# A change to a kernel

A Trainium2 kernel in Tile. Each change is traced through the code before it is run; then its result is given, and at the end why.

## The inputs

From the reference program:

~~~python
kernel_name = 'mk_adj_resnorm_d2_adj_512_56dca3'
def setup_inputs(seed: int = 0):
    np.random.seed(seed)
    _w = jnp.asarray
    def _rec_inputs():
        import jax
        import jax.numpy as jnp
        _gk = jax.random.key(seed)
        x = -0.0003929 + 0.9999 * jax.random.normal(jax.random.fold_in(_gk, 1), (64, 256, 512), jnp.float32)
        _a = jax.random.bernoulli(jax.random.fold_in(_gk, 2), 0.03125, (64, 256, 256))
        _a = jnp.logical_or(_a, jnp.swapaxes(_a, -1, -2))
        _a = jnp.logical_or(_a, jnp.eye(256, dtype=bool))
        _af = _a.astype(jnp.float32)
        _af = _af * jax.random.uniform(jax.random.fold_in(_gk, 3), (64, 256, 256), jnp.float32, 0.05, 1)
        adj = _af
        return x, adj
    x, adj = _rec_inputs()
    def _L0_gnn_setup():
        import jax, jax.numpy as jnp
        import numpy as np
        EPS = 1e-06
        key = jax.random.key(seed)
        k1, k2, k3 = jax.random.split(key, 3)
        B, N, F, O = (8, 4096, 512, 512)
        x = jax.random.normal(k1, (B, N, F), dtype=jnp.float32)
        adj = jax.random.uniform(k2, (B, N, N), dtype=jnp.float32)
        W = jax.random.normal(k3, (O, 2 * F), dtype=jnp.float32) * (1.0 / np.sqrt(2 * F))
        return {'x': x, 'adj': adj, 'W': W}
    _L0_gnn_all = _L0_gnn_setup()
    _L0_gnn_in = {k: v for k, v in _L0_gnn_all.items() if k in ('W', )}
    del _L0_gnn_all
    def _L1_gnn_setup():
        import jax, jax.numpy as jnp
        import numpy as np
        EMBED_DIM = 512
        NUM_HEADS = 8
        HEAD_DIM = EMBED_DIM // NUM_HEADS
        SCALE = HEAD_DIM ** (-0.5)
        B, S = (16, 1024)
        key = jax.random.key(seed)
        ks = jax.random.split(key, 12)
        init = lambda k, shape: jax.random.normal(k, shape, dtype=jnp.float32) * EMBED_DIM ** (-0.5)
        return {'x': jax.random.normal(ks[0], (B, S, EMBED_DIM), dtype=jnp.float32), 'adj_matrix': jax.random.uniform(ks[1], (B, S, S), dtype=jnp.float32), 'bond_matrix': jax.random.uniform(ks[2], (B, S, S), dtype=jnp.float32), 'Wq': init(ks[3], (EMBED_DIM, EMBED_DIM)), 'bq': jnp.zeros((EMBED_DIM,), jnp.float32), 'Wk': init(ks[4], (EMBED_DIM, EMBED_DIM)), 'bk': jnp.zeros((EMBED_DIM,), jnp.float32), 'Wv': init(ks[5], (EMBED_DIM, EMBED_DIM)), 'bv': jnp.zeros((EMBED_DIM,), jnp.float32), 'Wo': init(ks[6], (EMBED_DIM, EMBED_DIM)), 'bo': jnp.zeros((EMBED_DIM,), jnp.float32), 'seq_len': S}
    _L1_gnn_all = _L1_gnn_setup()
    _L1_gnn_in = {k: v for k, v in _L1_gnn_all.items() if k in ('Wq', 'bq', 'Wk', 'bk', 'Wv', 'bv', 'Wo', 'bo', )}
    del _L1_gnn_all
    return {
        "x": x,
        "adj": adj,
        "L0_gnn_W": _L0_gnn_in["W"],
        "L1_gnn_Wq": _L1_gnn_in["Wq"],
        "L1_gnn_bq": _L1_gnn_in["bq"],
        "L1_gnn_Wk": _L1_gnn_in["Wk"],
        "L1_gnn_bk": _L1_gnn_in["bk"],
        "L1_gnn_Wv": _L1_gnn_in["Wv"],
        "L1_gnn_bv": _L1_gnn_in["bv"],
        "L1_gnn_Wo": _L1_gnn_in["Wo"],
        "L1_gnn_bo": _L1_gnn_in["bo"],
    }
~~~

## The kernel

This version passes the check below.

~~~python
from contextlib import ExitStack
import concourse.bass as bass
import concourse.tile as tile
from concourse import mybir
from concourse._compat import with_exitstack
F32 = mybir.dt.float32
AF = mybir.ActivationFunctionType
ALU = mybir.AluOpType
AX = mybir.AxisListType
P = 128
LN_EPS = 1e-5
DEG_EPS = 1e-6
@with_exitstack
def kernel_body(
    ctx: ExitStack,
    tc: tile.TileContext,
    x: bass.AP,
    adj: bass.AP,
    w0t: bass.AP,
    wqt: bass.AP,
    bq: bass.AP,
    wkt: bass.AP,
    bk: bass.AP,
    wvt: bass.AP,
    bv: bass.AP,
    wot: bass.AP,
    bo: bass.AP,
    out: bass.AP,
):
    nc = tc.nc
    B, N, F = x.shape
    H = 8
    D = F // H
    NT = N // P
    FC = F // P
    L = 32
    A = P // L
    QSCALE = 2.0 * D ** -0.5
    const = ctx.enter_context(tc.tile_pool(name="const", bufs=1))
    sb = ctx.enter_context(tc.tile_pool(name="sb", bufs=2))
    small = ctx.enter_context(tc.tile_pool(name="small", bufs=6))
    bounce = ctx.enter_context(tc.tile_pool(name="bounce", bufs=2, space=bass.MemoryType.DRAM))
    ps_sc = ctx.enter_context(tc.tile_pool(name="ps_sc", bufs=4, space=bass.MemoryType.PSUM))
    ps_mm = ctx.enter_context(tc.tile_pool(name="ps_mm", bufs=3, space=bass.MemoryType.PSUM))
    ps_pc = ctx.enter_context(tc.tile_pool(name="ps_pc", bufs=1, space=bass.MemoryType.PSUM))
    def token_rows(tile, dram, a):
        rows = dram.rearrange("(a t l) f -> a l t f", a=A, t=NT)
        return tile[a * L : (a + 1) * L], rows[a]
    xs, adjs, zxs = {}, {}, {}
    def load(b):
        if b >= B:
            return
        zxs[b] = sb.tile([P, A, NT, F // A], F32, tag="z", name=f"z_x_{b}", bufs=4)
        for a in range(A):
            nc.sync.dma_start(
                out=zxs[b][a * L : (a + 1) * L].rearrange("m b t k -> m (b t) k"),
                in_=x[b, :, a * P : (a + 1) * P].rearrange("(g m) k -> m g k", m=L),
            )
        adjs[b] = sb.tile([P, NT, N], F32, tag="adj", name=f"adj_{b}", bufs=5)
        xs[b] = sb.tile([P, NT, F], F32, tag="x", name=f"x_{b}", bufs=5)
        for tile_, dram in ((adjs[b], adj[b]), (xs[b], x[b])):
            for a in range(A):
                dst, src = token_rows(tile_, dram, a)
                nc.sync.dma_start(out=dst, in_=src)
    neg_half = const.tile([P, 1], F32, name="neg_half")
    nc.gpsimd.memset(neg_half, -0.5)
    load(0)
    w0 = const.tile([P, FC, 2, F], F32, name="w0")
    wq = const.tile([P, FC, F], F32, name="wq")
    wk = const.tile([P, FC, F], F32, name="wk")
    wv = const.tile([P, FC, F], F32, name="wv")
    wo = const.tile([P, FC, F], F32, name="wo")
    def load_mixed(dst, dram):
        mixed = dram.rearrange("(a c l) o -> a l c o", a=A, c=FC)
        for a in range(A):
            nc.scalar.dma_start(out=dst[a * L : (a + 1) * L], in_=mixed[a])
    load_mixed(w0[:, :, 1], w0t[F:])
    load_mixed(w0[:, :, 0], w0t[:F])
    for dst, dram in ((wq, wqt), (wk, wkt), (wv, wvt)):
        load_mixed(dst, dram)
    nc.scalar.dma_start(out=wo, in_=wot.rearrange("(c p) o -> p c o", p=P))
    bq_sb = const.tile([P, FC], F32, name="bq_sb")
    bk_sb = const.tile([P, FC], F32, name="bk_sb")
    nc.scalar.dma_start(out=bq_sb, in_=bq)
    nc.scalar.dma_start(out=bk_sb, in_=bk)
    bv_sb = const.tile([P, F], F32, name="bv_sb")
    bo_sb = const.tile([P, F], F32, name="bo_sb")
    nc.scalar.dma_start(out=bv_sb, in_=bv.to_broadcast([P, F]))
    nc.scalar.dma_start(out=bo_sb, in_=bo.to_broadcast([P, F]))
    nc.vector.tensor_scalar(bq_sb, bq_sb, QSCALE, None, ALU.mult)
    def layer_norm(dst, src, tag):
        stats = small.tile([P, 6], F32, tag="stats", name=f"stats_{tag}")
        nc.vector.bn_stats(stats, src)
        mv = small.tile([P, 2], F32, tag="mv", name=f"mv_{tag}")
        nc.vector.bn_aggr(mv, stats)
        ve = small.tile([P, 1], F32, tag="ve", name=f"ve_{tag}")
        nc.gpsimd.tensor_scalar(ve, mv[:, 1:2], LN_EPS, None, ALU.add)
        rstd = small.tile([P, 1], F32, tag="rstd", name=f"rstd_{tag}")
        nc.gpsimd.tensor_tensor(rstd, ve, neg_half, ALU.pow)
        nc.vector.tensor_scalar(dst, src, mv[:, 0:1], rstd, ALU.subtract, ALU.mult)
    def transposed(dst, src, tag):
        C = dst.shape[1]
        way = bounce.tile([NT * A, L, A * C * L], F32, tag=f"way{C}", name=f"way_{tag}")
        nc.sync.dma_start(out=way.rearrange("(t b) m k -> (b m) t k", t=NT), in_=src)
        z = sb.tile([P, NT, A, C * L], F32, tag="z", name=f"z_{tag}", bufs=4)
        for a in range(A):
            nc.sync.dma_start(
                out=z[a * L : (a + 1) * L].rearrange("m t b k -> m (t b) k"),
                in_=way[:, :, a * C * L : (a + 1) * C * L].rearrange("g m k -> m g k"),
            )
        nc.vector.transpose(
            dst.rearrange("p c t (b m) -> p (t b) c m", m=L),
            z.rearrange("p t b (c l) -> p (t b) c l", l=L),
        )
    def transposed_s(dst, src, tag):
        _, _, C, R, _ = dst.shape
        z = sb.tile([P, A, C, R, L], F32, tag="z", name=f"z_{tag}", bufs=4)
        nc.vector.transpose(
            z.rearrange("p a c r l -> p r (a c) l"), src.rearrange("p r (k l) -> p r k l", l=L)
        )
        way = bounce.tile([A, L, A, C * R * L], F32, tag="way_s", name=f"way_{tag}", bufs=4)
        nc.sync.dma_start(
            out=way.rearrange("b l a k -> (b l) (a k)"), in_=z.rearrange("p a c r l -> p (a c r l)")
        )
        for a in range(A):
            nc.sync.dma_start(
                out=dst[a * L : (a + 1) * L].rearrange("l b c r m -> l b (c r m)"),
                in_=way[:, :, a].rearrange("b l k -> l b k"),
            )
    xTs, aTs, ybs, x1Ts, qs, ks, vs, sTs, cTs, pcs = {}, {}, {}, {}, {}, {}, {}, {}, {}, {}
    def prepare(b):
        xTs[b] = sb.tile([P, FC, NT, P], F32, tag="xT", name=f"xT_{b}")
        z = zxs.pop(b)
        for t in range(NT):
            nc.vector.transpose(
                xTs[b][:, :, t].rearrange("p c (b m) -> p b c m", m=L),
                z[:, :, t].rearrange("p b (c l) -> p b c l", l=L),
            )
        deg = small.tile([P, NT], F32, tag="deg", name=f"deg_{b}")
        nc.vector.tensor_reduce(deg, adjs[b], AX.X, ALU.add)
        nc.vector.tensor_scalar(deg, deg, DEG_EPS, None, ALU.max)
        rdeg = small.tile([P, NT], F32, tag="rdeg", name=f"rdeg_{b}")
        nc.vector.reciprocal(rdeg, deg)
        an = sb.tile([P, NT, N], F32, tag="an", name=f"an_{b}")
        for t in range(NT):
            nc.vector.tensor_scalar(an[:, t], adjs[b][:, t], rdeg[:, t : t + 1], None, ALU.mult)
        aTs[b] = sb.tile([P, NT, NT, P], F32, tag="aT", name=f"aT_{b}")
        transposed(aTs[b], an, f"a_{b}")
    def neighbours(b):
        ybs[b] = sb.tile([P, NT, F], F32, tag="yb", name=f"yb_{b}")
        for t in range(NT):
            ps = ps_mm.tile([P, F], F32, tag="mm", name=f"py_{b}_{t}")
            for c in range(FC):
                nc.tensor.matmul(
                    ps, lhsT=xTs[b][:, c, t], rhs=w0[:, c, 1], start=(c == 0), stop=(c == FC - 1)
                )
            nc.scalar.copy(ybs[b][:, t], ps)
    def own(b):
        pos = []
        for t in range(NT):
            ps = ps_mm.tile([P, F], F32, tag="mm", name=f"po_{b}_{t}")
            for c in range(FC):
                nc.tensor.matmul(ps, lhsT=xTs[b][:, c, t], rhs=w0[:, c, 0], start=(c == 0), stop=False)
            pos.append(ps)
        del xTs[b]
        return pos
    def layer0(b, pos):
        aT, yb = aTs.pop(b), ybs.pop(b)
        x1 = xs[b]
        for t in range(NT):
            for j in range(NT):
                nc.tensor.matmul(
                    pos[t], lhsT=aT[:, j, t], rhs=yb[:, j], start=False, stop=(j == NT - 1)
                )
            h = sb.tile([P, F], F32, tag="h", name=f"h0_{b}_{t}", bufs=3)
            nc.vector.scalar_tensor_tensor(h, pos[t], 0.0, x1[:, t], ALU.max, ALU.add)
            layer_norm(x1[:, t], h, f"0_{b}_{t}")
        x1Ts[b] = sb.tile([P, FC, NT, P], F32, tag="x1T", name=f"x1T_{b}", bufs=1)
        transposed(x1Ts[b], x1, f"x1_{b}")
        for t in range(NT):
            nc.gpsimd.tensor_tensor(x1[:, t], x1[:, t], bo_sb, ALU.add)
    def queries_keys(b):
        qs[b] = sb.tile([P, FC, N], F32, tag="qT", name=f"qT_{b}")
        ks[b] = sb.tile([P, FC, N], F32, tag="kT", name=f"kT_{b}")
        x1T = x1Ts[b]
        for fc in range(FC):
            ps = ps_mm.tile([P, 2, N], F32, tag="mm", name=f"pq_{b}_{fc}")
            for j, w in enumerate((wq, wk)):
                for c in range(FC):
                    nc.tensor.matmul(
                        ps[:, j],
                        lhsT=w[:, c, fc * P : (fc + 1) * P],
                        rhs=x1T[:, c],
                        start=(c == 0),
                        stop=(c == FC - 1),
                    )
            for j, (dst, bias, scale) in enumerate(((qs[b], bq_sb, QSCALE), (ks[b], bk_sb, 1.0))):
                nc.scalar.activation(
                    dst[:, fc], ps[:, j], AF.Identity, bias=bias[:, fc : fc + 1], scale=scale
                )
    def values(b):
        vs[b] = sb.tile([P, NT, F], F32, tag="v", name=f"v_{b}")
        x1T = x1Ts.pop(b)
        for t in range(NT):
            ps = ps_mm.tile([P, F], F32, tag="mm", name=f"pv_{b}_{t}")
            for c in range(FC):
                nc.tensor.matmul(
                    ps, lhsT=x1T[:, c, t], rhs=wv[:, c], start=(c == 0), stop=(c == FC - 1)
                )
            nc.vector.tensor_tensor(vs[b][:, t], ps, bv_sb, ALU.add)
    def attend(b, hps):
        qT, kT, aj = qs[b], ks[b], adjs[b]
        scs = {
            (hp, j): ps_sc.tile([P, NT, N], F32, tag="sc", name=f"sc_{b}_{hp}_{j}")
            for hp in hps
            for j in range(2)
        }
        for hp in hps:
            for t in range(NT):
                for j in range(2):
                    d = slice(j * D, (j + 1) * D)
                    nc.tensor.matmul(
                        scs[hp, j][:, t],
                        lhsT=qT[d, hp, t * P : (t + 1) * P],
                        rhs=kT[d, hp].rearrange("d (t b m) -> d b t m", t=NT, m=L),
                        start=True,
                        stop=True,
                    )
        for hp in hps:
            s = sb.tile([P, 2, NT, N], F32, tag="s", name=f"s_{b}_{hp}", bufs=3)
            for j in range(2):
                nc.vector.tensor_tensor(s[:, j], scs[hp, j], aj, ALU.mult)
            nmax = small.tile([P, 2, NT], F32, tag="nmax", name=f"nmax_{b}_{hp}")
            nc.vector.tensor_reduce(nmax, s, AX.X, ALU.max, negate=True)
            total = small.tile([P, 2, NT], F32, tag="total", name=f"total_{b}_{hp}")
            for j in range(2):
                for t in range(NT):
                    nc.scalar.activation(
                        s[:, j, t],
                        s[:, j, t],
                        AF.Exp,
                        bias=nmax[:, j, t : t + 1],
                        accum_out=total[:, j, t : t + 1],
                    )
            rtotal = small.tile([P, 2, NT], F32, tag="rtotal", name=f"rtotal_{b}_{hp}")
            nc.vector.reciprocal(rtotal, total)
            for j in range(2):
                for t in range(NT):
                    nc.vector.tensor_scalar(
                        s[:, j, t], s[:, j, t], rtotal[:, j, t : t + 1], None, ALU.mult
                    )
            sTs[b, hp] = sb.tile([P, A, NT, 2 * NT, L], F32, tag="sT", name=f"sT_{b}_{hp}", bufs=4)
            transposed_s(sTs[b, hp], s.rearrange("p j t k -> p (j t) k"), f"s_{b}_{hp}")
    def context(b, hps):
        if b not in cTs:
            cTs[b] = sb.tile([P, FC, N], F32, tag="ctxT", name=f"ctxT_{b}")
        ps = ps_pc.tile([P, len(hps), N], F32, tag="pc", name=f"pc_{b}_{hps[0]}")
        for n, hp in enumerate(hps):
            sT = sTs.pop((b, hp))
            for c in range(NT):
                for j in range(2):
                    h = 2 * hp + j
                    nc.tensor.matmul(
                        ps[j * D : (j + 1) * D, n],
                        lhsT=vs[b][:, c, h * D : (h + 1) * D],
                        rhs=sT[:, :, c, j * NT : (j + 1) * NT].rearrange("p b t m -> p t b m"),
                        start=(c == 0),
                        stop=(c == NT - 1),
                    )
        nc.scalar.copy(cTs[b][:, hps[0] : hps[-1] + 1], ps)
    def project(b):
        cT, x1 = cTs.pop(b), xs.pop(b)
        o = sb.tile([P, NT, F], F32, tag="o", name=f"o_{b}")
        for t in range(NT):
            ps = ps_mm.tile([P, F], F32, tag="mm", name=f"po1_{b}_{t}")
            for c in range(FC):
                nc.tensor.matmul(
                    ps,
                    lhsT=cT[:, c, t * P : (t + 1) * P],
                    rhs=wo[:, c],
                    start=(c == 0),
                    stop=(c == FC - 1),
                )
            h = sb.tile([P, F], F32, tag="h", name=f"h1_{b}_{t}", bufs=3)
            nc.vector.tensor_tensor(h, ps, x1[:, t], ALU.add)
            layer_norm(o[:, t], h, f"1_{b}_{t}")
        for a in range(A):
            src, dst = token_rows(o, out[b], a)
            nc.sync.dma_start(out=dst, in_=src)
    FIRST, SECOND = (0, 1), (2, 3)
    def iteration(i):
        load(i + 4)
        if 0 <= i < B:
            attend(i, FIRST)
        if 0 <= i + 2 < B:
            neighbours(i + 2)
        if 0 <= i < B:
            attend(i, SECOND)
        if 0 <= i + 2 < B:
            layer0(i + 2, own(i + 2))
        if 0 <= i + 3 < B:
            prepare(i + 3)
        if 0 <= i - 1 < B:
            project(i - 1)
        if 0 <= i < B:
            context(i, FIRST)
        if 0 <= i + 1 < B:
            queries_keys(i + 1)
        if 0 <= i < B:
            context(i, SECOND)
            adjs.pop(i)
        if 0 <= i + 1 < B:
            values(i + 1)
    with tc.manual_schedule(engines={mybir.EngineType.PE}):
        for i in range(-3, B + 1):
            iteration(i)
def kernel(
    x, adj, L0_gnn_W, L1_gnn_Wq, L1_gnn_bq, L1_gnn_Wk, L1_gnn_bk, L1_gnn_Wv, L1_gnn_bv, L1_gnn_Wo, L1_gnn_bo
):
    import numpy as np
    import concourse.bacc as bacc
    from concourse.bass_utils import run_bass_kernel_spmd
    given = {
        "x": x,
        "adj": adj,
        "w0t": np.asarray(L0_gnn_W).T,
        "wqt": np.asarray(L1_gnn_Wq).T,
        "bq": np.asarray(L1_gnn_bq).reshape(-1, P).T,
        "wkt": np.asarray(L1_gnn_Wk).T,
        "bk": np.asarray(L1_gnn_bk).reshape(-1, P).T,
        "wvt": np.asarray(L1_gnn_Wv).T,
        "bv": np.asarray(L1_gnn_bv).reshape(1, -1),
        "wot": np.asarray(L1_gnn_Wo).T,
        "bo": np.asarray(L1_gnn_bo).reshape(1, -1),
    }
    nc = bacc.Bacc("TRN2", target_bir_lowering=False, num_devices=1)
    arrays, args = {}, []
    for name, a in given.items():
        a = np.ascontiguousarray(a)
        arrays[f"in_{name}_dram"] = a
        args.append(
            nc.dram_tensor(f"in_{name}_dram", a.shape, mybir.dt.from_np(a.dtype), kind="ExternalInput").ap()
        )
    out = nc.dram_tensor("out_dram", x.shape, F32, kind="ExternalOutput").ap()
    with tile.TileContext(nc) as tc:
        kernel_body(tc, *args, out)
    r = run_bass_kernel_spmd(nc, [arrays], core_ids=[0])
    return r.results[0]["out_dram"]
~~~

## The check

Each version is built for the chip and then run in the instruction-level simulator with its race detector on. The run must end, and the outputs must be finite and agree with the reference within bounds. A version can fail by a data race, a semaphore race, a deadlock, NaN or inf, wrong values, a read of memory that it has not written, or a refusal by the build. The simulator fills memory that was never written with NaN and refuses most reads of bytes that still belong to an earlier tile. Tile gives a tile its slot at its first write; tiles of one tag take their slots in the order in which the code first writes them, while other ready work may be reordered; a deadlock over slots is found when the kernel is built.

## Change 1, to the kernel above

~~~diff
--- before.py
+++ after.py
@@ -33,61 +33,96 @@
     D = F // H
     NT = N // P
     FC = F // P
+    G = F // 2
     L = 32
     A = P // L
     QSCALE = 2.0 * D ** -0.5
     const = ctx.enter_context(tc.tile_pool(name="const", bufs=1))
-    sb = ctx.enter_context(tc.tile_pool(name="sb", bufs=2))
+    sb = ctx.enter_context(tc.tile_pool(name="sb", bufs=1))
     small = ctx.enter_context(tc.tile_pool(name="small", bufs=6))
     bounce = ctx.enter_context(tc.tile_pool(name="bounce", bufs=2, space=bass.MemoryType.DRAM))
-    ps_sc = ctx.enter_context(tc.tile_pool(name="ps_sc", bufs=4, space=bass.MemoryType.PSUM))
-    ps_mm = ctx.enter_context(tc.tile_pool(name="ps_mm", bufs=3, space=bass.MemoryType.PSUM))
-    ps_pc = ctx.enter_context(tc.tile_pool(name="ps_pc", bufs=1, space=bass.MemoryType.PSUM))
+    banks = ctx.enter_context(tc.tile_pool(name="banks", bufs=8, space=bass.MemoryType.PSUM))
+    def bank(name):
+        return banks.tile([P, F], F32, tag="ps", name=name)
     def token_rows(tile, dram, a):
         rows = dram.rearrange("(a t l) f -> a l t f", a=A, t=NT)
         return tile[a * L : (a + 1) * L], rows[a]
     xs, adjs, zxs = {}, {}, {}
-    def load(b):
+    def load_turned(b):
         if b >= B:
             return
-        zxs[b] = sb.tile([P, A, NT, F // A], F32, tag="z", name=f"z_x_{b}", bufs=4)
+        zxs[b] = sb.tile([P, A, NT, F // A], F32, tag="z", name=f"z_x_{b}", bufs=3)
         for a in range(A):
             nc.sync.dma_start(
                 out=zxs[b][a * L : (a + 1) * L].rearrange("m b t k -> m (b t) k"),
                 in_=x[b, :, a * P : (a + 1) * P].rearrange("(g m) k -> m g k", m=L),
             )
-        adjs[b] = sb.tile([P, NT, N], F32, tag="adj", name=f"adj_{b}", bufs=5)
-        xs[b] = sb.tile([P, NT, F], F32, tag="x", name=f"x_{b}", bufs=5)
-        for tile_, dram in ((adjs[b], adj[b]), (xs[b], x[b])):
-            for a in range(A):
-                dst, src = token_rows(tile_, dram, a)
-                nc.sync.dma_start(out=dst, in_=src)
+    def load_rows(tiles, dram, b, tag):
+        if b >= B:
+            return
+        tiles[b] = sb.tile([P, NT, dram.shape[2]], F32, tag=tag, name=f"{tag}_{b}", bufs=4)
+        for a in range(A):
+            dst, src = token_rows(tiles[b], dram[b], a)
+            nc.sync.dma_start(out=dst, in_=src)
     neg_half = const.tile([P, 1], F32, name="neg_half")
     nc.gpsimd.memset(neg_half, -0.5)
-    load(0)
-    w0 = const.tile([P, FC, 2, F], F32, name="w0")
-    wq = const.tile([P, FC, F], F32, name="wq")
-    wk = const.tile([P, FC, F], F32, name="wk")
-    wv = const.tile([P, FC, F], F32, name="wv")
-    wo = const.tile([P, FC, F], F32, name="wo")
-    def load_mixed(dst, dram):
-        mixed = dram.rearrange("(a c l) o -> a l c o", a=A, c=FC)
-        for a in range(A):
-            nc.scalar.dma_start(out=dst[a * L : (a + 1) * L], in_=mixed[a])
-    load_mixed(w0[:, :, 1], w0t[F:])
-    load_mixed(w0[:, :, 0], w0t[:F])
-    for dst, dram in ((wq, wqt), (wk, wkt), (wv, wvt)):
-        load_mixed(dst, dram)
-    nc.scalar.dma_start(out=wo, in_=wot.rearrange("(c p) o -> p c o", p=P))
-    bq_sb = const.tile([P, FC], F32, name="bq_sb")
-    bk_sb = const.tile([P, FC], F32, name="bk_sb")
-    nc.scalar.dma_start(out=bq_sb, in_=bq)
-    nc.scalar.dma_start(out=bk_sb, in_=bk)
-    bv_sb = const.tile([P, F], F32, name="bv_sb")
+    B11, B21, B22, T1, T2, T3, T4 = range(7)
+    w0 = const.tile([P, 7, 2, 2, G], F32, name="w0")
+    wqk = const.tile([P, 7, 2, 2, G], F32, name="wqk")
+    wv = const.tile([P, 7, 2, G], F32, name="wv")
+    wo = const.tile([P, 7, 2, G], F32, name="wo")
+    def load_blocks(queue, dst, dram, swapped=False, natural=False):
+        for blk, kh, nh in ((B11, 0, 0), (T3, 0, 1), (B21, 1, 0), (B22, 1, 1)):
+            nh ^= swapped
+            cols = dram[:, nh * G : (nh + 1) * G]
+            if natural:
+                rows = cols.rearrange("(c p) o -> p c o", p=P)
+                queue.dma_start(out=dst(slice(None), blk), in_=rows[:, 2 * kh : 2 * kh + 2])
+                continue
+            rows = cols.rearrange("(a c l) o -> a l c o", a=A, c=FC)
+            for a in range(A):
+                queue.dma_start(
+                    out=dst(slice(a * L, (a + 1) * L), blk), in_=rows[a, :, 2 * kh : 2 * kh + 2]
+                )
+    def sum_blocks(engine, w):
+        for dst, a, b in ((T1, T3, B11), (T2, B22, T1), (T3, B22, T3), (T4, B21, T2)):
+            engine.tensor_tensor(w[:, dst], w[:, a], w[:, b], ALU.subtract)
+    load_turned(0)
+    load_blocks(nc.scalar, lambda p, k: w0[p, k, :, 1], w0t[F:])
+    load_blocks(nc.scalar, lambda p, k: w0[p, k, :, 0], w0t[:F])
+    load_rows(adjs, adj, 0, "adj")
+    load_rows(xs, x, 0, "x")
+    load_blocks(nc.scalar, lambda p, k: wqk[p, k, :, 0], wqt, swapped=True)
+    load_blocks(nc.scalar, lambda p, k: wqk[p, k, :, 1], wkt, swapped=True)
+    load_blocks(nc.scalar, lambda p, k: wv[p, k], wvt)
+    load_blocks(nc.scalar, lambda p, k: wo[p, k], wot, natural=True)
+    bqk = const.tile([P, 2, FC], F32, name="bqk")
+    nc.scalar.dma_start(out=bqk[:, 0], in_=bq)
+    nc.scalar.dma_start(out=bqk[:, 1], in_=bk)
+    bvT = const.tile([P, FC], F32, name="bvT")
+    nc.scalar.dma_start(out=bvT, in_=bv.rearrange("o (c p) -> p (o c)", p=P))
     bo_sb = const.tile([P, F], F32, name="bo_sb")
-    nc.scalar.dma_start(out=bv_sb, in_=bv.to_broadcast([P, F]))
     nc.scalar.dma_start(out=bo_sb, in_=bo.to_broadcast([P, F]))
-    nc.vector.tensor_scalar(bq_sb, bq_sb, QSCALE, None, ALU.mult)
+    sum_blocks(nc.vector, w0.rearrange("p k c m o -> p k (c m o)"))
+    nc.vector.tensor_scalar(bqk[:, 0], bqk[:, 0], QSCALE, None, ALU.mult)
+    for k in (B11, T3, B21, B22):
+        nc.vector.tensor_scalar(wqk[:, k, :, 0], wqk[:, k, :, 0], QSCALE, None, ALU.mult)
+    sum_blocks(nc.vector, wqk.rearrange("p k c m o -> p k (c m o)"))
+    sum_blocks(nc.gpsimd, wv.rearrange("p k c o -> p k (c o)"))
+    bv_all = sb.tile([P, FC, P], F32, tag="h", name="bv_all", bufs=3)
+    nc.vector.tensor_copy(bv_all, bvT.unsqueeze(2).to_broadcast([P, FC, P]))
+    ps = bank("p_bv")
+    for n, blocks in enumerate(((B11, B21), (T3, B22))):
+        for c in range(FC):
+            nc.tensor.matmul(
+                ps[:, n * G : (n + 1) * G],
+                lhsT=bv_all[:, c],
+                rhs=wo[:, blocks[c // 2], c % 2],
+                start=(c == 0),
+                stop=(c == FC - 1),
+            )
+    nc.vector.tensor_tensor(bo_sb, ps, bo_sb, ALU.add)
+    sum_blocks(nc.gpsimd, wo.rearrange("p k c o -> p k (c o)"))
     def layer_norm(dst, src, tag):
         stats = small.tile([P, 6], F32, tag="stats", name=f"stats_{tag}")
         nc.vector.bn_stats(stats, src)
@@ -98,11 +133,13 @@
         rstd = small.tile([P, 1], F32, tag="rstd", name=f"rstd_{tag}")
         nc.gpsimd.tensor_tensor(rstd, ve, neg_half, ALU.pow)
         nc.vector.tensor_scalar(dst, src, mv[:, 0:1], rstd, ALU.subtract, ALU.mult)
-    def transposed(dst, src, tag):
-        C = dst.shape[1]
+    def outward(src, C, tag):
         way = bounce.tile([NT * A, L, A * C * L], F32, tag=f"way{C}", name=f"way_{tag}")
         nc.sync.dma_start(out=way.rearrange("(t b) m k -> (b m) t k", t=NT), in_=src)
-        z = sb.tile([P, NT, A, C * L], F32, tag="z", name=f"z_{tag}", bufs=4)
+        return way
+    def transposed(dst, way, tag):
+        C = dst.shape[1]
+        z = sb.tile([P, NT, A, C * L], F32, tag="z", name=f"z_{tag}", bufs=3)
         for a in range(A):
             nc.sync.dma_start(
                 out=z[a * L : (a + 1) * L].rearrange("m t b k -> m (t b) k"),
@@ -114,7 +151,7 @@
         )
     def transposed_s(dst, src, tag):
         _, _, C, R, _ = dst.shape
-        z = sb.tile([P, A, C, R, L], F32, tag="z", name=f"z_{tag}", bufs=4)
+        z = sb.tile([P, A, C, R, L], F32, tag="z", name=f"z_{tag}", bufs=3)
         nc.vector.transpose(
             z.rearrange("p a c r l -> p r (a c) l"), src.rearrange("p r (k l) -> p r k l", l=L)
         )
@@ -127,102 +164,169 @@
                 out=dst[a * L : (a + 1) * L].rearrange("l b c r m -> l b (c r m)"),
                 in_=way[:, :, a].rearrange("b l k -> l b k"),
             )
-    xTs, aTs, ybs, x1Ts, qs, ks, vs, sTs, cTs, pcs = {}, {}, {}, {}, {}, {}, {}, {}, {}, {}
+    def token_sums(src, tag):
+        def block(t, kh):
+            return src[:, 2 * kh : 2 * kh + 2, t]
+        sums = sb.tile([P, 4, 2, P], F32, tag="sums", name=f"sums_{tag}", bufs=3)
+        s1, s2, s3, s4 = (sums[:, k] for k in range(4))
+        nc.gpsimd.tensor_tensor(s1, block(1, 0), block(1, 1), ALU.add)
+        nc.gpsimd.tensor_tensor(s2, s1, block(0, 0), ALU.subtract)
+        nc.gpsimd.tensor_tensor(s3, block(0, 0), block(1, 0), ALU.subtract)
+        nc.gpsimd.tensor_tensor(s4, block(0, 1), s2, ALU.subtract)
+        return {1: block(0, 0), 2: block(0, 1), 3: s4, 4: block(1, 1), 5: s1, 6: s2, 7: s3}
+    WEIGHTS = {1: B11, 2: B21, 3: B22, 4: T4, 5: T1, 6: T2, 7: T3}
+    def winograd(multiply, keep, part, psums):
+        pa, pb, pc = psums
+        def join(ps, t, n):
+            nc.vector.tensor_tensor(part(t, n), ps, part(t, n), ALU.add)
+        multiply(5, pc, True)
+        keep(pc, 1, 1)
+        yield
+        multiply(1, pa, True)
+        keep(pa, 0, 0)
+        yield
+        multiply(3, pc, False)
+        yield
+        multiply(6, pa, False)
+        keep(pa, 0, 1)
+        yield
+        join(pc, 0, 1)
+        multiply(2, pb, True)
+        join(pb, 0, 0)
+        yield
+        multiply(7, pa, False)
+        join(pa, 1, 1)
+        yield
+        multiply(4, pa, False)
+        keep(pa, 1, 0)
+        yield
+    def together(*works):
+        works = [w for w in works if w is not None]
+        while works:
+            works = [w for w in works if next(w, works) is not works]
+    xTs, aTs, x1Ts, qks, vs, sTs, cTs = {}, {}, {}, {}, {}, {}, {}
+    xSs, x1Ss, cSs, ways = {}, {}, {}, {}
     def prepare(b):
-        xTs[b] = sb.tile([P, FC, NT, P], F32, tag="xT", name=f"xT_{b}")
+        xT = sb.tile([P, FC, NT, P], F32, tag="xT", name=f"xT_{b}")
         z = zxs.pop(b)
         for t in range(NT):
             nc.vector.transpose(
-                xTs[b][:, :, t].rearrange("p c (b m) -> p b c m", m=L),
+                xT[:, :, t].rearrange("p c (b m) -> p b c m", m=L),
                 z[:, :, t].rearrange("p b (c l) -> p b c l", l=L),
             )
+        xSs[b] = token_sums(xT, f"x_{b}")
         deg = small.tile([P, NT], F32, tag="deg", name=f"deg_{b}")
         nc.vector.tensor_reduce(deg, adjs[b], AX.X, ALU.add)
         nc.vector.tensor_scalar(deg, deg, DEG_EPS, None, ALU.max)
         rdeg = small.tile([P, NT], F32, tag="rdeg", name=f"rdeg_{b}")
         nc.vector.reciprocal(rdeg, deg)
-        an = sb.tile([P, NT, N], F32, tag="an", name=f"an_{b}")
+        an = sb.tile([P, NT, N], F32, tag="h", name=f"an_{b}", bufs=3)
         for t in range(NT):
             nc.vector.tensor_scalar(an[:, t], adjs[b][:, t], rdeg[:, t : t + 1], None, ALU.mult)
         aTs[b] = sb.tile([P, NT, NT, P], F32, tag="aT", name=f"aT_{b}")
-        transposed(aTs[b], an, f"a_{b}")
-    def neighbours(b):
-        ybs[b] = sb.tile([P, NT, F], F32, tag="yb", name=f"yb_{b}")
+        transposed(aTs[b], outward(an, NT, f"a_{b}"), f"a_{b}")
+    oys = {}
+    def project0(b):
+        left = xSs.pop(b)
+        oy = sb.tile([P, 2, NT, F], F32, tag="oy", name=f"oy_{b}")
+        oys[b] = oy
+        pc, pa, pb = (bank(f"p0{s}_{b}").rearrange("p (m o) -> p m o", m=2) for s in "cab")
+        def multiply(k, ps, start):
+            for c in range(2):
+                nc.tensor.matmul(
+                    ps,
+                    lhsT=left[k][:, c],
+                    rhs=w0[:, WEIGHTS[k], c],
+                    start=start and c == 0,
+                    stop=True,
+                    skip_group_check=True,
+                )
+        def part(t, n):
+            return oy[:, :, t, n * G : (n + 1) * G]
+        def keep(ps, t, n):
+            nc.scalar.copy(part(t, n), ps)
+        return winograd(multiply, keep, part, (pa, pb, pc))
+    def layer0(b):
+        aT, oy, x1 = aTs.pop(b), oys.pop(b), xs[b]
         for t in range(NT):
-            ps = ps_mm.tile([P, F], F32, tag="mm", name=f"py_{b}_{t}")
-            for c in range(FC):
-                nc.tensor.matmul(
-                    ps, lhsT=xTs[b][:, c, t], rhs=w0[:, c, 1], start=(c == 0), stop=(c == FC - 1)
-                )
-            nc.scalar.copy(ybs[b][:, t], ps)
-    def own(b):
-        pos = []
-        for t in range(NT):
-            ps = ps_mm.tile([P, F], F32, tag="mm", name=f"po_{b}_{t}")
-            for c in range(FC):
-                nc.tensor.matmul(ps, lhsT=xTs[b][:, c, t], rhs=w0[:, c, 0], start=(c == 0), stop=False)
-            pos.append(ps)
-        del xTs[b]
-        return pos
-    def layer0(b, pos):
-        aT, yb = aTs.pop(b), ybs.pop(b)
-        x1 = xs[b]
-        for t in range(NT):
+            ps = bank(f"pm_{b}_{t}")
             for j in range(NT):
                 nc.tensor.matmul(
-                    pos[t], lhsT=aT[:, j, t], rhs=yb[:, j], start=False, stop=(j == NT - 1)
+                    ps, lhsT=aT[:, j, t], rhs=oy[:, 1, j], start=(j == 0), stop=(j == NT - 1)
                 )
-            h = sb.tile([P, F], F32, tag="h", name=f"h0_{b}_{t}", bufs=3)
-            nc.vector.scalar_tensor_tensor(h, pos[t], 0.0, x1[:, t], ALU.max, ALU.add)
+            h = oy[:, 0, t]
+            nc.vector.tensor_tensor(h, ps, h, ALU.add)
+            nc.vector.scalar_tensor_tensor(h, h, 0.0, x1[:, t], ALU.max, ALU.add)
             layer_norm(x1[:, t], h, f"0_{b}_{t}")
-        x1Ts[b] = sb.tile([P, FC, NT, P], F32, tag="x1T", name=f"x1T_{b}", bufs=1)
-        transposed(x1Ts[b], x1, f"x1_{b}")
+        ways[b] = outward(x1, FC, f"x1_{b}")
         for t in range(NT):
             nc.gpsimd.tensor_tensor(x1[:, t], x1[:, t], bo_sb, ALU.add)
+    def turn1(b):
+        x1T = sb.tile([P, FC, NT, P], F32, tag="x1T", name=f"x1T_{b}")
+        transposed(x1T, ways.pop(b), f"x1_{b}")
+        x1Ss[b] = token_sums(x1T, f"x1_{b}")
     def queries_keys(b):
-        qs[b] = sb.tile([P, FC, N], F32, tag="qT", name=f"qT_{b}")
-        ks[b] = sb.tile([P, FC, N], F32, tag="kT", name=f"kT_{b}")
-        x1T = x1Ts[b]
-        for fc in range(FC):
-            ps = ps_mm.tile([P, 2, N], F32, tag="mm", name=f"pq_{b}_{fc}")
-            for j, w in enumerate((wq, wk)):
-                for c in range(FC):
-                    nc.tensor.matmul(
-                        ps[:, j],
-                        lhsT=w[:, c, fc * P : (fc + 1) * P],
-                        rhs=x1T[:, c],
-                        start=(c == 0),
-                        stop=(c == FC - 1),
+        left = x1Ss[b]
+        qk = sb.tile([P, 2, FC, N], F32, tag="qk", name=f"qk_{b}")
+        qks[b] = qk
+        pc, pa, pb = (bank(f"pq{s}_{b}").rearrange("p (m j q) -> p m j q", m=2, j=2) for s in "cab")
+        def multiply(k, ps, start):
+            for m in range(2):
+                for j in range(2):
+                    for c in range(2):
+                        nc.tensor.matmul(
+                            ps[:, m, j],
+                            lhsT=wqk[:, WEIGHTS[k], c, m, j * P : (j + 1) * P],
+                            rhs=left[k][:, c],
+                            start=start and m == j == c == 0,
+                            stop=True,
+                            skip_group_check=True,
+                        )
+        def part(t, n):
+            return qk[:, :, 2 * (1 - n) : 2 * (1 - n) + 2, t * P : (t + 1) * P]
+        def keep(ps, t, n):
+            for m in range(2):
+                for j in range(2):
+                    c = 2 * (1 - n) + j
+                    nc.scalar.activation(
+                        part(t, n)[:, m, j], ps[:, m, j], AF.Identity, bias=bqk[:, m, c : c + 1]
                     )
-            for j, (dst, bias, scale) in enumerate(((qs[b], bq_sb, QSCALE), (ks[b], bk_sb, 1.0))):
-                nc.scalar.activation(
-                    dst[:, fc], ps[:, j], AF.Identity, bias=bias[:, fc : fc + 1], scale=scale
+        return winograd(multiply, keep, part, (pa, pb, pc))
+    def thirds(what, b):
+        pc, pa, pb = (bank(f"{what}{s}_{b}")[:, :G] for s in "cab")
+        return pa, pb, pc
+    def right_weights(left, w):
+        def multiply(k, ps, start):
+            for c in range(2):
+                nc.tensor.matmul(
+                    ps,
+                    lhsT=left[k][:, c],
+                    rhs=w[:, WEIGHTS[k], c],
+                    start=start and c == 0,
+                    stop=True,
+                    skip_group_check=True,
                 )
+        return multiply
     def values(b):
-        vs[b] = sb.tile([P, NT, F], F32, tag="v", name=f"v_{b}")
-        x1T = x1Ts.pop(b)
-        for t in range(NT):
-            ps = ps_mm.tile([P, F], F32, tag="mm", name=f"pv_{b}_{t}")
-            for c in range(FC):
-                nc.tensor.matmul(
-                    ps, lhsT=x1T[:, c, t], rhs=wv[:, c], start=(c == 0), stop=(c == FC - 1)
-                )
-            nc.vector.tensor_tensor(vs[b][:, t], ps, bv_sb, ALU.add)
+        left = x1Ss.pop(b)
+        v = sb.tile([P, NT, F], F32, tag="v", name=f"v_{b}", bufs=2)
+        vs[b] = v
+        def part(t, n):
+            return v[:, t, n * G : (n + 1) * G]
+        def keep(ps, t, n):
+            nc.scalar.copy(part(t, n), ps)
+        return winograd(right_weights(left, wv), keep, part, thirds("pv", b))
     def attend(b, hps):
-        qT, kT, aj = qs[b], ks[b], adjs[b]
-        scs = {
-            (hp, j): ps_sc.tile([P, NT, N], F32, tag="sc", name=f"sc_{b}_{hp}_{j}")
-            for hp in hps
-            for j in range(2)
-        }
+        qk, aj = qks[b], adjs[b]
+        scs = {(hp, j): bank(f"sc_{b}_{hp}_{j}").rearrange("p (t k) -> p t k", t=NT) for hp in hps for j in range(2)}
         for hp in hps:
             for t in range(NT):
                 for j in range(2):
                     d = slice(j * D, (j + 1) * D)
                     nc.tensor.matmul(
                         scs[hp, j][:, t],
-                        lhsT=qT[d, hp, t * P : (t + 1) * P],
-                        rhs=kT[d, hp].rearrange("d (t b m) -> d b t m", t=NT, m=L),
+                        lhsT=qk[d, 0, hp, t * P : (t + 1) * P],
+                        rhs=qk[d, 1, hp].rearrange("d (t b m) -> d b t m", t=NT, m=L),
                         start=True,
                         stop=True,
                     )
@@ -253,8 +357,8 @@
             transposed_s(sTs[b, hp], s.rearrange("p j t k -> p (j t) k"), f"s_{b}_{hp}")
     def context(b, hps):
         if b not in cTs:
-            cTs[b] = sb.tile([P, FC, N], F32, tag="ctxT", name=f"ctxT_{b}")
-        ps = ps_pc.tile([P, len(hps), N], F32, tag="pc", name=f"pc_{b}_{hps[0]}")
+            cTs[b] = sb.tile([P, FC, NT, P], F32, tag="ctxT", name=f"ctxT_{b}")
+        ps = bank(f"pc_{b}_{hps[0]}").rearrange("p (n q) -> p n q", n=len(hps))
         for n, hp in enumerate(hps):
             sT = sTs.pop((b, hp))
             for c in range(NT):
@@ -267,50 +371,59 @@
                         start=(c == 0),
                         stop=(c == NT - 1),
                     )
-        nc.scalar.copy(cTs[b][:, hps[0] : hps[-1] + 1], ps)
-    def project(b):
-        cT, x1 = cTs.pop(b), xs.pop(b)
-        o = sb.tile([P, NT, F], F32, tag="o", name=f"o_{b}")
-        for t in range(NT):
-            ps = ps_mm.tile([P, F], F32, tag="mm", name=f"po1_{b}_{t}")
-            for c in range(FC):
-                nc.tensor.matmul(
-                    ps,
-                    lhsT=cT[:, c, t * P : (t + 1) * P],
-                    rhs=wo[:, c],
-                    start=(c == 0),
-                    stop=(c == FC - 1),
-                )
-            h = sb.tile([P, F], F32, tag="h", name=f"h1_{b}_{t}", bufs=3)
-            nc.vector.tensor_tensor(h, ps, x1[:, t], ALU.add)
-            layer_norm(o[:, t], h, f"1_{b}_{t}")
-        for a in range(A):
-            src, dst = token_rows(o, out[b], a)
-            nc.sync.dma_start(out=dst, in_=src)
+        nc.scalar.copy(
+            cTs[b][:, hps[0] : hps[-1] + 1].rearrange("p n t q -> p n (t q)"), ps
+        )
+        if hps[-1] == FC - 1:
+            cSs[b] = token_sums(cTs[b], f"c_{b}")
+    hs = {}
+    def project1(b):
+        cTs.pop(b)
+        left, x1 = cSs.pop(b), xs[b]
+        hs[b] = [sb.tile([P, F], F32, tag="h", name=f"h1_{b}_{t}", bufs=3) for t in range(NT)]
+        def rest(t, n):
+            return x1[:, t, n * G : (n + 1) * G]
+        def part(t, n):
+            return hs[b][t][:, n * G : (n + 1) * G]
+        def keep(ps, t, n):
+            nc.vector.tensor_tensor(part(t, n), ps, rest(t, n), ALU.add)
+        return winograd(right_weights(left, wo), keep, part, thirds("po", b))
+    def finish(b):
+        xs.pop(b)
+        for t, h in enumerate(hs.pop(b)):
+            layer_norm(h, h, f"1_{b}_{t}")
+            for a in range(A):
+                rows = out[b].rearrange("(a t l) f -> a t l f", a=A, t=NT)
+                nc.sync.dma_start(out=rows[a, t], in_=h[a * L : (a + 1) * L])
     FIRST, SECOND = (0, 1), (2, 3)
     def iteration(i):
-        load(i + 4)
+        if i + 4 > 0:
+            load_turned(i + 4)
         if 0 <= i < B:
             attend(i, FIRST)
-        if 0 <= i + 2 < B:
-            neighbours(i + 2)
+        two, end = 0 <= i + 2 < B, 0 <= i - 1 < B
+        together(project0(i + 2) if two else None, project1(i - 1) if end else None)
+        if end:
+            finish(i - 1)
+        if i + 3 > 0:
+            load_rows(xs, x, i + 3, "x")
         if 0 <= i < B:
             attend(i, SECOND)
-        if 0 <= i + 2 < B:
-            layer0(i + 2, own(i + 2))
+            adjs.pop(i)
+        if two:
+            layer0(i + 2)
+        if i + 4 > 0:
+            load_rows(adjs, adj, i + 4, "adj")
         if 0 <= i + 3 < B:
             prepare(i + 3)
-        if 0 <= i - 1 < B:
-            project(i - 1)
         if 0 <= i < B:
             context(i, FIRST)
         if 0 <= i + 1 < B:
-            queries_keys(i + 1)
+            together(queries_keys(i + 1), values(i + 1))
         if 0 <= i < B:
             context(i, SECOND)
-            adjs.pop(i)
-        if 0 <= i + 1 < B:
-            values(i + 1)
+        if two:
+            turn1(i + 2)
     with tc.manual_schedule(engines={mybir.EngineType.PE}):
         for i in range(-3, B + 1):
             iteration(i)
~~~

### Trace

1. The diff in order.
- Pools: `sb` defaults to 1 buffer. One PSUM pool `banks` has 8 slots of [P, 512] fp32.
- Loads: `load_turned` (z, 3 slots) and `load_rows` (adj and x, 4 slots each).
- Weights: seven blocks per matrix, `load_blocks`, `sum_blocks`, `bqk`, and `bv` folded into `bo_sb` through `p_bv`.
- `outward`/`transposed` are split; `token_sums` (tag sums, 3) is new.
- `winograd` is a generator, and `together` steps such generators in turn. `project0`, `queries_keys`, `values` and `project1` use them.
- `layer0`, `turn1`, `attend`, `context`, `finish` and the order in `iteration` change.

2. Algebra. With A(t,kh) the token blocks, `token_sums` gives s1=A21+A22, s2=s1-A11, s3=A11-A21, s4=A12-s2. `load_blocks` puts B12 in slot T3. `sum_blocks` runs T1=B12-B11, T2=B22-T1, T3=B22-B12 (in place, after T1 has read it), T4=B21-T2.
 - pc=P5, kept to C22; pa=P1, kept to C11.
 - pc becomes P5+P3; pa becomes P1+P6, kept to C12; `join(pc, 0, 1)` gives P1+P6+P5+P3 = C12.
 - `join(pb, 0, 0)` gives P1+P2 = C11.
 - P7 goes into pa and `join(pa, 1, 1)` gives P1+P6+P7+P5 = C22.
 - P4=A22(B21-T2) goes into pa, kept to C21. The sign matches T4 as computed.
 Expanding C21: A11B11+s2T2+s3T3+A22B21-A22T2 reduces to A21B11+A22B21. All four blocks are right.

3. Is the swap for queries and keys consistent? `nh ^= swapped` puts column half 1 in B11, and `part` for n=0 takes chunks `2 * (1 - n)`=2,3. The bias index `c = 2 * (1 - n) + j` matches. Every output block receives exactly one `keep`, so one bias. QSCALE is applied to the four loaded q blocks before `sum_blocks`, and to `bqk[:, 0]`. Consistent.

4. PSUM bits. `start and m == j == c == 0` is true only for the first of eight matmuls of a product. Could the other three 128-column regions add stale data? The Trainium skill's PSUM page says the first flag clears the bits of the whole bank on the written quadrants, and a later unflagged matmul overwrites where the bit is clear. M=128 covers all quadrants. Region (0,1) at c=0 overwrites, at c=1 adds. Products 3, 6, 7 and 4 have start False and add, as wanted. In `project0` one matmul spans all 512 columns; in `thirds` 256 columns with one group. Reads between products are of finished, synchronised partial sums, which that page allows. In `p_bv` the second start clears bits only after n=0 is complete.

5. Bias folding. Normalised attention rows sum to 1, so bv adds bv·Wo. `bvT` is (c p) and `wo` is natural (c p). `blocks[c // 2], c % 2` picks B11/B21, then T3/B22. T3 still holds B12 there: the subtraction on wo comes after in the code, so the tracked write-after-read orders it. `bo_sb` is finished before `layer0` adds it to x1.

6. Layouts and operands. `w0[p, k, :, 1]` is [32,2,256], as are its source rows. `oy[:, 1, j]` is the neighbour part and `oy[:, 0, t]` the own part, matching w0t halves 1 and 0. GpSimd sums read xT, x1T and ctxT, all SBUF. `join` and `keep` on Vector have one PSUM input. The qk join has three free dimensions on each side. The ctxT view "p n (t q)" keeps the old addresses.

7. Does `together` drop the last step? `next(w, works)` returns None at each of seven yields and the old list only on exhaustion, so all work is emitted; two empty works leave the loop unentered.

8. Slots, middle trip i=10.
 - adj: 10..13 live; `attend(10, SECOND)` ends 10, then 14 loads: 4.
 - x: `project1(9)` reads x_9, then x_13 loads beside 10, 11, 12: 4.
 - xT_12 ends in `project0(12)`, xT_13 is written in `prepare(13)`.
 - aT_12 ends in `layer0(12)` before aT_13. oy_12 lives within the trip.
 - qk_10 ends in the second attend before qk_11. x1T_11 ends with qk and values before `turn1(12)`. ctxT_9 ends in `project1(9)` before `context(10)`.
 - v_10 is needed by `context(10, SECOND)` after v_11 is written: 2 slots.
 - sums: x_12 and c_9 end in the first `together`; x_13, x1_11; then c_10 after x1_11's last matmul, then x1_12: at most 3.
 - h: h1_9 twice, then an_13: 3.

9. z has 3 slots, the tightest. z_x_13 and z_x_14 are both held until `prepare(13)`, leaving one. The four z_s tiles pass through it: each is written by Vector, drained to `way_s`, then released. sT slots for batch 10 were freed by `context(9)`, earlier on PE. Then z_x_13 is released by prepare, z_a_13 follows, then z_x1_12, whose x1T slot is free by step 8. Could `project0(12)` wait for a bank that needs xT_13? No: score banks are drained through s (3) and that one z slot, neither needing `prepare(13)`. No cycle.

10. Banks. Four scores plus six thirds exceed 8, but only pc, pa of both works are first written beside the scores; the two pb wait for score reads, which do not depend on them. First trip i=-3: z_x_0 then z_x_1, adj_0 present for `prepare(0)`. At i=-2, x_0 is present for `layer0(0)`, x_1 loads then. Last trip i=64 runs `project1(63)` and `finish(63)` only; x_63 was loaded at i=60.

11. SBUF bytes per partition.
 - const: w0 28672, wqk 28672, wv 14336, wo 14336, bo 2048, three small tiles 96: 88160.
 - sb: z 12288, adj 8192, x 16384, h 6144, sums 12288, xT 4096, aT 2048, oy 8192, x1T 4096, qk 8192, v 8192, s 12288, sT 16384, ctxT 4096: 122880.
 - small: nine tags, six slots, 32 bytes: 1728.
 Total 212768 against about 208 KiB: it fits with little left, if nothing else is reserved. PSUM is 8 slots of one bank, exactly full.

12. First reads. Each h1 and oy quarter gets a `keep` before its `join`, and `layer_norm` reads h only after all quarters. In `finish` rows[a, t] is [32, 512], equal to h[32 rows]. Fp32 throughout keeps the extra sums' rounding small next to normalised outputs.

13. Forecast: no fault stands. The riskiest new access is the unflagged qk matmul into columns the start did not write; the bank-wide clearing of bits closes it. The remaining doubt is the thin SBUF margin, and the single free z slot, which still makes progress.

Verdict before the run: it passes the check (chance of passing: 82 in 100).

### Result

The version passed the check.

## Why change 1 passed

A near version deadlocked:

~~~text
DeadlockException: Deadlock detected!
Tile x_4_1104 (needed by I-1105, InstDMACopy from kernel.py::66) is waiting for a slot of tag 'x' of pool 'sb' (bufs=4); all of that tag's slots are held by x_0_117, x_1_284, x_2_396, x_3_679.
Tile xT_4_1220 (needed by I-1221, InstStreamTranspose from kernel.py::209) is waiting for a slot of tag 'xT' of pool 'sb' (bufs=1); all of that tag's slots are held by xT_3_795.
Tile v_1_835 (needed by I-909, InstTensorTensor from kernel.py::321) is waiting for a slot of tag 'v' of pool 'sb' (bufs=1); all of that tag's slots are held by v_0_479.
[cut]
~~~

From that version to this one (the hunks that bear on the fault; 10 others are left out):

~~~diff
--- before.py
+++ after.py
@@ -174,26 +176,28 @@
         return {1: block(0, 0), 2: block(0, 1), 3: s4, 4: block(1, 1), 5: s1, 6: s2, 7: s3}
     WEIGHTS = {1: B11, 2: B21, 3: B22, 4: T4, 5: T1, 6: T2, 7: T3}
-    def winograd(multiply, keep, join, last, psums):
+    def winograd(multiply, keep, part, psums):
         pa, pb, pc = psums
+        def join(ps, t, n):
+            nc.vector.tensor_tensor(part(t, n), ps, part(t, n), ALU.add)
         multiply(5, pc, True)
-        m5 = keep(5, pc, 1, 1)
+        keep(pc, 1, 1)
         yield
         multiply(1, pa, True)
-        m1 = keep(1, pa, 0, 0)
+        keep(pa, 0, 0)
         yield
         multiply(3, pc, False)
         yield
         multiply(6, pa, False)
-        u2 = keep(2, pa, 0, 1)
-        yield
-        join(0, 1, pc, u2)
+        keep(pa, 0, 1)
+        yield
+        join(pc, 0, 1)
         multiply(2, pb, True)
-        join(0, 0, pb, m1)
+        join(pb, 0, 0)
         yield
         multiply(7, pa, False)
-        join(1, 1, pa, m5)
+        join(pa, 1, 1)
         yield
         multiply(4, pa, False)
-        last(pa)
+        keep(pa, 1, 0)
         yield
     def together(*works):
@@ -277,50 +279,42 @@
                             lhsT=wqk[:, WEIGHTS[k], c, m, j * P : (j + 1) * P],
                             rhs=left[k][:, c],
-                            start=start and c == 0,
-                            stop=(c == 1),
+                            start=start and m == j == c == 0,
+                            stop=True,
+                            skip_group_check=True,
                         )
-        def biased(dst, ps, n):
+        def part(t, n):
+            return qk[:, :, 2 * (1 - n) : 2 * (1 - n) + 2, t * P : (t + 1) * P]
+        def keep(ps, t, n):
             for m in range(2):
                 for j in range(2):
                     c = 2 * (1 - n) + j
                     nc.scalar.activation(
-                        dst[:, m, j], ps[:, m, j], AF.Identity, bias=bqk[:, m, c : c + 1]
+                        part(t, n)[:, m, j], ps[:, m, j], AF.Identity, bias=bqk[:, m, c : c + 1]
                     )
-        def keep(k, ps, t, n):
-            m = kept(k, b, "q", [P, 2, G]).rearrange("p m (j q) -> p m j q", j=2)
-            biased(m, ps, n)
-            return m
-        def part(t, n):
-            return qk[:, :, 2 * (1 - n) : 2 * (1 - n) + 2, t * P : (t + 1) * P]
-        def join(t, n, ps, m):
-            nc.vector.tensor_tensor(part(t, n), ps, m, ALU.add)
-        def last(ps):
-            biased(part(1, 0), ps, 0)
-        return winograd(multiply, keep, join, last, (pa, pb, pc))
+        return winograd(multiply, keep, part, (pa, pb, pc))
     def thirds(what, b):
-        two, one = bank(f"{what}ac_{b}"), bank(f"{what}b_{b}")
-        return two[:, :G], one[:, :G], two[:, G:]
+        pc, pa, pb = (bank(f"{what}{s}_{b}")[:, :G] for s in "cab")
+        return pa, pb, pc
     def right_weights(left, w):
         def multiply(k, ps, start):
             for c in range(2):
                 nc.tensor.matmul(
-                    ps, lhsT=left[k][:, c], rhs=w[:, WEIGHTS[k], c], start=start and c == 0, stop=(c == 1)
+                    ps,
+                    lhsT=left[k][:, c],
+                    rhs=w[:, WEIGHTS[k], c],
+                    start=start and c == 0,
+                    stop=True,
+                    skip_group_check=True,
                 )
         return multiply
     def values(b):
         left = x1Ss.pop(b)
-        v = sb.tile([P, NT, F], F32, tag="v", name=f"v_{b}")
+        v = sb.tile([P, NT, F], F32, tag="v", name=f"v_{b}", bufs=2)
         vs[b] = v
-        def keep(k, ps, t, n):
-            m = kept(k, b, "v", [P, G])
-            nc.scalar.copy(m, ps)
-            return m
         def part(t, n):
             return v[:, t, n * G : (n + 1) * G]
-        def join(t, n, ps, m):
-            nc.vector.tensor_tensor(part(t, n), ps, m, ALU.add)
-        def last(ps):
-            nc.scalar.copy(part(1, 0), ps)
-        return winograd(right_weights(left, wv), keep, join, last, thirds("pv", b))
+        def keep(ps, t, n):
+            nc.scalar.copy(part(t, n), ps)
+        return winograd(right_weights(left, wv), keep, part, thirds("pv", b))
     def attend(b, hps):
         qk, aj = qks[b], adjs[b]
~~~

The tightest place is `v`. In `iteration`, `values(i + 1)` runs before `context(i, SECOND)`, which still reads `vs[b]` of batch i. PE keeps code order under `tc.manual_schedule`. At i=0, `keep(pc, 1, 1)` first writes v_1, and `multiply(3, pc, False)` must wait for that read of pc. With one slot, v_1 would wait for v_0, whose last reader stands behind that multiply on PE. `bufs=2` in `values` breaks the cycle.

The near version had `name=f"v_{b}")` with the pool default of 1, and its message says v_1 waits while v_0 holds the only slot. There the first write of v_1 was the join (I-909 is an InstTensorTensor). `thirds` put pa and pc in one bank, `two`, so `multiply(7, pa, False)` had to wait for that join's read of pc, and `context(0, SECOND)` came later on PE. The x_4 and xT_4 waits likely follow: x_0 is last read in `project1(0)` and xT_3 in `project0(3)`, both at i=1.

The message is cut, so a part played by the sums, sT or `turn1` edits is not excluded; each alone is not run. The rule comes from the code's order and the message.

The trace in hindsight. Step 8 decided it: "v_10 is needed by `context(10, SECOND)` after v_11 is written: 2 slots". It did not spell out that PE order would make one slot a cycle.

Recounted: const 88160, sb 122880 and small 1728 give 212768 bytes, a little below the limit of about 208 KiB; sums peak at three (x_12, c_9 and x1_11 in the first `together` of i=10); the generator has seven yields.

Step 11 rested on a guess, "if nothing else is reserved". The result settles that doubt and the single free z slot of step 9, both for the builder. The unflagged matmuls of step 4 passed in the simulator; for the chip they rest on the Trainium skill's PSUM page.

To carry over. When a pipelined kernel fixes PE order and a change has the next batch's tile written before the current batch's last PE read of the same tag, check that the tag has two slots. If it has one, check whether a PE instruction ahead of that read waits on the blocked write, through a PSUM region or a shared bank.
